# A change to a kernel

A Trainium2 kernel in raw Bass. Each change is traced through the code before it is run; then its result is given, and at the end why.

## The inputs

From the reference program:

~~~python
kernel_name = 'mk_vit_tower_cls_d1_tok_img1024_r4_2eb281'
~~~

The reference program's inputs, by name, type and shape:

~~~text
x: float32 [16, 3, 256, 256]
cls_tok: float32 [1, 1, 256]
L0_attn_in_proj_w: float32 [768, 256]
L0_attn_in_proj_b: float32 [768]
L0_attn_out_w: float32 [256, 256]
L0_attn_out_b: float32 [256]
L0_ffn_w1: float32 [1024, 256]
L0_ffn_conv_w: float32 [1024, 1, 3]
L0_ffn_conv_b: float32 [1024]
L0_ffn_w2: float32 [256, 1024]
~~~

## The kernel

This version passes the check below. Parts that the changes do not touch are left out, as marked.

~~~python
from contextlib import ExitStack
import concourse.bass as bass
from concourse import mybir
ALU = mybir.AluOpType
ACT = mybir.ActivationFunctionType
AX = mybir.AxisListType.X
F32 = mybir.dt.float32
F16 = mybir.dt.float16
BF16 = mybir.dt.bfloat16
I32 = mybir.dt.int32
I16 = mybir.dt.int16
P = 128
B, CH, H, W = 16, 3, 256, 256
# ... lines 14 to 22 stand in the diff
GROUPS = B // GB
BLK = P // GB
ROWS = H // BLK
ROW9 = ROWS + 1
PAIRS = ROWS // 2
PADW = W + 2
SLOTS = 32
HEADS, HD = 16, 16
HEADS_HALF = HEADS // 2
FF = 1024
FT = FF // P
DT = D // P
# ... lines 35 to 70 left out
class Chain:
# ... lines 72 to 80 left out
    def row(self, f):
        if f == 1:
            self.all()
def tower_kernel(nc, x, cls_tok, w_in, b_qk, b_v, w_out, b_out, w1, conv_w, conv_b, w2, const, out):
# ... lines 85 to 92 left out
    with ExitStack() as ctx:
# ... lines 94 to 111 left out
        out9 = sb("out9", [P, ROW9, D])
# ... lines 113 to 115 left out
        w2q = sb("w2q", [P, FT, D], BF16)
# ... lines 117 to 119 left out
        cw = sb("cw", [P, FT, 3])
        cb = sb("cb", [P, FT])
# ... lines 122 to 126 left out
        token = sb("token", [P, 8, ROW9])
# ... lines 128 to 132 left out
        xT = sb("xT", [P, DT, GB, S])
# ... lines 134 to 141 left out
        def arena(name, words):
            mem, used = sb(name, [P, words]), [0]
            def take(n):
# ... lines 145 to 149 left out
            return take, again
        take, again = arena("arena1", 18 * CH * W)
        tmp = [[take(CH * W).rearrange("p (c w) -> p c w", c=CH) for _ in range(6)] for _ in range(2)]
        for f in range(2):
            tmp[f].insert(1, take(CH * W).rearrange("p (c w) -> p c w", c=CH))
        edge = take(4 * CH * W).rearrange("p (r c w) -> p r c w", r=4, c=CH)
# ... lines 156 to 159 left out
        ln = [take(ROW9 * D).rearrange("p (r w) -> p r w", w=D) for _ in range(4)]
        fmax = take(ROW9 * P).rearrange("p (j b r) -> p j b r", j=ROW9, b=GB)
        s2B = fmax
        again()
        ydw_odd = take(FT * S).rearrange("p (t n) -> p t n", t=FT)
        take, again = arena("arena2", FT * ROW9 * P)
        stage, stage2, wwork = take(FT * D), take(FT * D), take(FT * D)
        mag_x, mag_y = [take(2 * CH * W).rearrange("p (f c w) -> p f c w", f=2, c=CH) for _ in range(2)]
        again()
        zs = take(ROW9 * D).rearrange("p (r w) -> p r w", w=D)
        again()
        y8 = take(ROWS * D).rearrange("p (r w) -> p r w", w=D)
        qtokT = take(DT * P).rearrange("p (t n) -> p t n", t=DT)
        qT = take(DT * P).rearrange("p (t n) -> p t n", t=DT)
        onecls = take(P)
        kT = take(2 * DT * S).rearrange("p (f t n) -> p f t n", f=2, t=DT)
        V = take(2 * 2 * D).rearrange("p (f t n) -> p f t n", f=2, t=2)
        qbd = take(DT * HEADS_HALF * SLOTS).rearrange("p (t h q) -> p t h q", t=DT, q=SLOTS)
        attn = take(4 * S).rearrange("p (g n) -> p g n", g=4)
        attnT = take(2 * 2 * 2 * P).rearrange("p (f t n) -> p f t n", f=2, t=2)
        attnT2 = take(2 * 2 * P).rearrange("p (f n) -> p f n", f=2)
        share = take(D).rearrange("p (g d) -> p g d", g=4)
        ctxm = take(D)
        ctxT = take(DT * P).rearrange("p (t n) -> p t n", t=DT)
        osel = qtokT.rearrange("p t n -> p (t n)")
        sm = take(4 * 4).rearrange("p (k g) -> p k g", k=4)
        again()
        f4 = take(FT * ROW9 * P).rearrange("p (t j b r) -> p t j b r", t=FT, j=ROW9, b=GB)
# ... lines 188 to 243 left out
        diagonals = sem("diagonals")
        conv_psum = sem("conv_psum"); conv_taken = sem("conv_taken")
# ... lines 246 to 281 left out
        zi_ready = sem("zi_ready"); zs_ready = sem("zs_ready"); zT_psum = sem("zT_psum"); zT_taken = sem("zT_taken")
# ... lines 283 to 302 left out
        def _(sp):
# ... lines 304 to 317 left out
            sp.dma_start(stage2.rearrange("p (t n) -> p t n", t=FT),
# ... lines 319 to 354 left out
            def store(g):
                sp.wait_ge(out_ready, g + 1)
                for b in range(GB):
                    sp.dma_start(out[bass.ds(g * GB + b, 1), 1:S, :].rearrange("o (p r) d -> (o p) r d", r=ROWS),
                                 out9[b * BLK:(b + 1) * BLK, 0:ROWS, :]).then_inc(out_done, 16)
                sp.dma_start(out[bass.ds(g * GB, GB), 0, :], out9[0:P:BLK, ROWS, :]).then_inc(out_done, 16)
# ... lines 361 to 367 left out
        def _(pool):
# ... lines 369 to 393 left out
            for g in range(GROUPS):
                for row in range(ROWS):
                    if g == 0 and row >= ROWS - 2:
                        row_done()
                        continue
                    if g > 0 and row % 2 == 0 and row < ROWS - 2:
                        carried_gy(g, row // 2 + 1)
                    pool.wait_ge(hypots, g * ROWS + row + 1)
                    for c in range(CH - 1):
                        n += 1
                        pool.dma_start(h9[:, row, :], others[:, row % 2, c, :], accum_op=ALU.add).then_inc(row_sums, 16)
# ... lines 405 to 407 left out
        def _(dve):
            v = nc.vector
            settled = [0]
            def settle():
                settled[0] += 1
                v.memset(idle[:, settled[0]:settled[0] + 1], 0.0)
# ... lines 414 to 421 left out
            def ordered_sum(step, rows, src, width, o, ready=None):
# ... lines 423 to 434 left out
                if ready is None:
# ... lines 436 to 438 left out
            def exact_root(step, val, o, n_root, ready=None):
# ... lines 440 to 454 left out
                if ready is None:
# ... lines 456 to 458 left out
            def rows_of(rows):
                return [a[:, 0:rows, :] for a in ln]
# ... lines 461 to 473 left out
            def norm_rows(step, rows, n_root, before_y=None):
# ... lines 475 to 495 left out
                if before_y is not None:
# ... lines 497 to 502 left out
            def px(row, w):
                return img[:, :, bass.ds(row, 1), w:w + W].rearrange("p c o w -> p c (o w)")
            def edge_row(o, row):
                return stt(o, px(row, 1), 2.0, px(row, 0), ALU.mult, ALU.add)
            def negative_edge_row(o, row):
                return stt(o, px(row, 1), -2.0, px(row, 0), ALU.mult, ALU.subtract)
            def hypotenuse(u, n2, i, slot, gx, gy):
                F = range(2)
                slot(0)
                for f in F:
                    mx = tmp[f][2]
                    dve.wait_ge(mags, n2 + f + 1)
# ... lines 515 to 518 left out
                for f in F:
                    mx, mn, mh = tmp[f][2:5]
                    dve.wait_ge(maxima, n2 + f + 1)
# ... lines 522 to 526 left out
                for f in F:
                    a, b, mx, mn, mh, ml, t = tmp[f]
                    dve.wait_ge(recips, n2 + f + 1)
                    u(tt(b, mx, t, ALU.mult))
                for f in F:
                    nt, b, mx, mn, mh, ml, t = tmp[f]
                    u(stt(nt, b, -2.0, t, ALU.add, ALU.mult))
                for f in F:
                    nt, q, mx, mn = tmp[f][0:4]
                    u.row(f)
                    stt(short(q), mn, -GRID, nt, ALU.mult, ALU.mult).then_inc(quot, 1)
                slot(2)
                for f in F:
                    nt, q, mx, mn, mh, ml, t = tmp[f]
                    dve.wait_ge(quot, n2 + f + 1)
                    u(stt(t, short(q), 1.0 / GRID, mh, ALU.mult, ALU.mult))
                for f in F:
                    nt, q, mx, mn, mh, ml, t = tmp[f]
                    u(tt(t, mn, t, ALU.subtract))
                for f in F:
                    nt, q, mx, mn, mh, ml, t = tmp[f]
                    u(stt(ml, short(q), 1.0 / GRID, ml, ALU.mult, ALU.mult))
                for f in F:
                    nt, q, mx, mn, mh, ml, t = tmp[f]
                    u(tt(t, t, ml, ALU.subtract))
                for f in F:
                    nt, q, mx, mn, mh, ml, t = tmp[f]
                    u(tt(t, t, nt, ALU.mult))
                for f in F:
                    nt, q, mx, r, mh, ml, t = tmp[f]
                    u.row(f)
                    stt(r, t, -GRID, short(q), ALU.mult, ALU.add).then_inc(ratio, 1)
                slot(3)
                for f in F:
                    nl, q, mx, r, hsq, qr, t = tmp[f]
                    dve.wait_ge(ratio, n2 + f + 1)
# ... lines 563 to 570 left out
                for f in F:
                    nl, q, mx, r, hsq, qr, t = tmp[f]
                    dve.wait_ge(hisq, n2 + f + 1)
                    u.row(f)
                    stt(hsq, hsq, GRID * GRID, t, ALU.add, ALU.subtract).then_inc(arg, 1)
                slot(5)
                for f in F:
                    y0, b = tmp[f][3:5]
                    dve.wait_ge(halfrecip, n2 + f + 1)
                    dve.wait_ge(rows_done, n2 + f + 1)
                    stt(sh16[:, f], b, 2.0, y0, ALU.mult, ALU.mult).then_inc(root16, 1)
                slot(6)
                for f in F:
                    rsq, b = tmp[f][0], tmp[f][4]
                    dve.wait_ge(root16sq, n2 + f + 1)
                    u(tt(rsq, b, rsq, ALU.subtract))
                for f in F:
                    rsq, b, mx, y0, x1 = tmp[f][0:5]
                    u.row(f)
                    stt(short(x1), rsq, STEP, y0, ALU.mult, ALU.mult).then_inc(rstep, 1)
                for f in F:
                    rsq, b, mx, y0, x1, xsq, t = tmp[f]
                    dve.wait_ge(rstep, n2 + f + 1)
# ... lines 594 to 601 left out
                for f in F:
                    rsq, xsq = tmp[f][0], tmp[f][5]
                    dve.wait_ge(rstepsq, n2 + f + 1)
# ... lines 605 to 615 left out
                for f in F:
                    rsq, b, mx = tmp[f][0:3]
                    u.row(f)
                    stt(others[:, f], rsq[:, 1:CH, :], 1.0 / GRID, mx[:, 1:CH, :], ALU.mult, ALU.mult).then_inc(hypots, 1)
                dve.wait_ge(hypots, n2 + 2)
            def magnitude_rows(g, i, slot):
                n2 = (g * PAIRS + i) * 2
                steps = U_STEPS if i == 0 else CARRIED_STEPS
                u = Chain(dve, vstep_u, (g - 1) * (U_STEPS + (PAIRS - 1) * CARRIED_STEPS) +
                          (U_STEPS + (i - 1) * CARRIED_STEPS if i else 0), lag=1)
                F = range(2)
                def with_carry(k):
                    if k == 5 and i < PAIRS - 1:
                        for f in F:
                            edge_row(tmp[f][1], 2 * i + f + 4).then_inc(carried, 1)
                    slot(k)
                if i == 0:
                    for f in F:
                        u(negative_edge_row(edge[:, 2 + f], f + 2))
                    for f in F:
                        gy = tmp[f][1]
                        u(tt(gy, px(f, 2), edge[:, 2 + f], ALU.add))
                    for f in F:
                        gy = tmp[f][1]
                        u(tt(gy, gy, edge[:, f], ALU.subtract))
                    for f in F:
                        gy = tmp[f][1]
                        u.row(f)
                        tt(gy, gy, px(f + 2, 2), ALU.subtract).then_inc(gy_ready, 1)
                slot(-2)
                for f in F:
                    u(stt(tmp[f][0], px(2 * i + f + 1, 2), 2.0, px(2 * i + f, 0), ALU.mult, ALU.subtract))
                for f in F:
                    u(stt(tmp[f][2], px(2 * i + f + 1, 0), -2.0, px(2 * i + f, 2), ALU.mult, ALU.add))
                slot(-1)
                for f in F:
                    u(tt(tmp[f][2], tmp[f][2], px(2 * i + f + 2, 0), ALU.subtract))
                for f in F:
                    u(tt(tmp[f][0], tmp[f][0], tmp[f][2], ALU.add))
                for f in F:
                    u.row(f)
                    tt(tmp[f][0], tmp[f][0], px(2 * i + f + 2, 2), ALU.add).then_inc(gx_ready, 1)
                hypotenuse(u, n2, i, with_carry, [t[0] for t in tmp], [t[1] for t in tmp])
                u.all()
                settle()
                assert u.n == steps, u.n
# ... lines 662 to 694 left out
            def first_group(u):
                first_gradients(u)
                for i in range(PAIRS):
# ... lines 698 to 708 left out
                    hypotenuse(u, 2 * i, i, feed, gx, gy)
                dve.wait_ge(hypots, ROWS)
                for c in range(CH - 1):
                    for row in range(ROWS - 2, ROWS):
                        u(tt(h9[:, row, :], h9[:, row, :], others[:, row % 2, c, :], ALU.add))
                u.all()
            def ffn_tiles(w, gf, j, k):
                conv, scale = TILE_SLOTS[k - 1] if k > 0 else (), TILE_SLOTS[k]
                nt = (gf * GB + 2 * j) * FT
                for tap in (0, 2):
                    for i in conv:
                        t = i % FT
                        yd, gp = (ydw, ydw_odd)[i // FT][:, t, :], gpad[:, i % 4, tap:tap + S]
                        if tap == 0:
                            dve.wait_ge(mid_ready, 2 * j * FT + i + 1)
# ... lines 724 to 726 left out
                        else:
                            if t == FT - 1:
                                w.all()
                            ins = stt(yd, gp, cw[:, t, tap:tap + 1], yd, ALU.mult, ALU.add)
                            if t == FT - 1:
# ... lines 732 to 734 left out
                for i in scale:
                    if conv and i % 4 == conv[-1] % 4:
                        w.all()
                    dve.wait_ge(g_psum, nt + i + 1)
                    v.tensor_copy(gpad[:, i % 4, 1:S + 1], (A0, A1, B0, B1)[i % 4][:, 0:S]).then_inc(gd_ready, 1)
            def hidden_maxima(gf, b):
                dve.wait_ge(f_ready, gf * GB + b + 1)
# ... lines 742 to 744 left out
            def ffn_quantize(step, gf, batches, meanwhile_1, meanwhile_2):
                am, sc, dq = small2[:, 0, :], small2[:, 1, :], small2[:, 2, :]
                for b in batches:
                    ins = hidden_maxima(gf, b)
                ins.then_inc(fmax_ready, 1)
                meanwhile_1()
                for k in range(3):
                    dve.wait_ge(fmaxT_psum, gf * 3 + k + 1)
# ... lines 753 to 756 left out
                dve.wait_ge(fmaxT_taken, gf * 3 + 3)
# ... lines 758 to 763 left out
                dve.wait_ge(row2_taken, gf * 3 + 3)
                f3 = f4.rearrange("p t j b r -> p t (j b r)")
                for t in range(FT):
                    if t > 1:
                        dve.wait_ge(fi_ready, gf * FT + t - 1)
                    tt(fi_tile(t), f3[:, t, :], s2B.rearrange("p j b r -> p (j b r)"), ALU.mult).then_inc(fi_ready, 1)
            def ffn_result(step, gf):
                dq = small2[:, 2, :]
                for k in range(5):
                    dve.wait_ge(o_psum, gf * 5 + k + 1)
                    r0, r1 = 2 * k, min(2 * k + 2, ROW9)
                    for r in range(r0, r1):
                        ins = stt(out9[:, r, :], (A0, A1, C0, C1, B0)[k][:, (r - r0) * D:(r - r0 + 1) * D],
                                  dq[:, r:r + 1], out9[:, r, :], ALU.mult, ALU.add)
                    ins.then_inc(o_taken, 1)
                dve.wait_ge(o_taken, gf * 5 + 5)
                v.memset(small[:, 15, 0:1], 0.0).then_inc(out_ready, 1)
                dve.wait_ge(out_ready, gf + 1)
                settle()
            def select(step, g):
# ... lines 784 to 787 left out
                for k in range(4):
                    settle()
                    step(v.max(best[:, k, :], src))
                    if k < 3:
                        settle()
# ... lines 793 to 828 left out
            def shares(step, g, b):
                nb = g * GB + b
                dve.wait_ge(exps, nb * 4 + 4)
                step(v.reciprocal(sm[:, 3, :], sm[:, 2, :]))
                step(tt(share, same_head.unsqueeze(1).to_broadcast([P, 4, 4 * HD]), bc(sm[:, 3, :], 4 * HD), ALU.mult))
            def own_heads(step, g, b):
                dve.wait_ge(ctx_psum, g * GB + b + 1)
                tt(ctxm, B1[:, 0:D], share.rearrange("p g d -> p (g d)"), ALU.mult).then_inc(ctxm_ready, 1)
            def context(step, g, b):
# ... lines 838 to 848 stand in the diff
                v.tensor_scalar(nmean, total, -1.0 / D, None, ALU.mult).then_inc(mean2, 1)
                step(v.tensor_reduce(top, out9[:, :, :], AX, ALU.max))
                step(v.tensor_reduce(low, out9[:, :, :], AX, ALU.min))
                dve.wait_ge(mean2, g + 1)
                step(tt(top, top, nmean, ALU.add))
                step(tt(low, low, nmean, ALU.add))
                step(stt(am, low, -1.0, top, ALU.mult, ALU.max))
                dve.wait_ge(root2, g + 1)
                step(v.reciprocal(rstd, rms))
                step(tt(am, am, rstd, ALU.mult))
                step(v.tensor_scalar(am, am, 1e-5, None, ALU.max))
                step(v.reciprocal(sc, am))
                step(stt(sc, sc, 127.0, rstd, ALU.mult, ALU.mult))
                step(v.tensor_scalar(dq, am, alpha[:, 0:1], None, ALU.mult))
                for row in range(ROW9):
                    ins = v.tensor_scalar(zi[:, row, :], out9[:, row, :], nmean[:, row:row + 1], sc[:, row:row + 1],
                                          ALU.add, ALU.mult)
                ins.then_inc(zi_ready, 1)
# ... lines 867 to 869 left out
            def first_rows(step, g):
# ... lines 871 to 873 left out
                settle()
            def slots_0(step, g):
                def slot(k):
                    if k == -2:
                        select(step, g)
                    if k == -1:
                        slots_to_onehots(step, g)
                    if k == 0: selected_tokens(step, g)
                    if k == 1: queries(step, g, 0)
                    if k == 2: score_maxima(step, g, 0)
                    if k == 3:
                        shares(step, g, 0)
                        queries(step, g, 1)
                    if k == 5: score_maxima(step, g, 1)
                    if k == 6: own_heads(step, g, 0)
                    if k == 7:
                        context(step, g, 0)
                        shares(step, g, 1)
                        queries(step, g, 2)
                    if k == 8: dve.wait_ge(h_saved, g + 1)
                return slot
            def slots_1(step, g):
                def slot(k):
                    if k == -2: score_maxima(step, g, 2)
                    if k == -1: own_heads(step, g, 1)
                    if k == 0:
                        context(step, g, 1)
                        shares(step, g, 2)
                        queries(step, g, 3)
                    if k == 2: score_maxima(step, g, 3)
                    if k == 3: own_heads(step, g, 2)
                    if k == 4:
                        context(step, g, 2)
                        shares(step, g, 3)
# ... lines 908 to 913 stand in the diff
            dve.wait_ge(table_in, 16)
            dve.wait_ge(const_in, 16 * 6)
            for k in range(DT):
                v.tensor_scalar(onehotT[:, k, :], ones, bv_col[:, k:k + 1], None, ALU.mult).then_inc(bv_ready, 1)
            for k in range(2):
                dve.wait_ge(wsum, k + 1)
                step(v.tensor_scalar(alpha[:, k:k + 1], (C0, C1)[k][:, 0:1], 1.0 / (FF * D), 1e-5, ALU.mult, ALU.max))
            v.reciprocal(wscale[:, :], alpha[:, :]).then_inc(wscale_ready, 1)
            step(v.tensor_scalar(alpha[:, :], alpha[:, :], 1.0 / 127.0, None, ALU.mult))
# ... lines 923 to 930 left out
            step(tt(bo_row[:, :], B0[:, 0:D], bo_row[:, :], ALU.add))
            v.tensor_scalar(bo_row[:, :], bo_row[:, :], col(K_KEEP), None, ALU.mult).then_inc(bo_ready, 1)
            dve.wait_ge(bo_ready, 1)
            settle()
            assert norm_step.n == NORM_STEPS - 1, norm_step.n
            with dve.Fori(1, GROUPS) as g:
                gl = g - 1
                norm_step = Chain(dve, vnorm, g * NORM_STEPS - 1)
                step = Chain(dve, vstep, gl * G_STEPS)
# ... lines 940 to 949 stand in the diff
                ffn_result(step, gl)
                assert (norm_step.n, step.n) == (NORM_STEPS, G_STEPS), (norm_step.n, step.n)
            gl = GROUPS - 1
            step = Chain(dve, vstep, gl * G_STEPS)
            select(step, gl)
            slots_to_onehots(step, gl)
            selected_tokens(step, gl)
            queries(step, gl, 0)
            score_maxima(step, gl, 0)
            for b in range(GB):
                if b < GB - 1:
                    queries(step, gl, b + 1)
                shares(step, gl, b)
                if b < GB - 1:
                    score_maxima(step, gl, b + 1)
# ... lines 965 to 971 stand in the diff
                for k in range(len(TILE_SLOTS)):
                    ffn_tiles(w, gl, j, k)
                hidden_maxima(gl, 2 * j)
                dve.wait_ge(y_conv, 2 * j + 2)
                settle()
            ffn_quantize(step, gl, range(1, GB, 2), lambda: None, lambda: None)
            ffn_result(step, gl)
        @block.scalar
        def _(act):
            s = nc.scalar
            def norm_squares(src, ready, g, rows):
                before = g * ROWS + (ROW9 - rows)
                for j in range(rows):
                    act.wait_ge(ready, before + j + 1)
                    ins = s.activation(ln[1][:, j, :], src(j), ACT.Square)
                ins.then_inc(squares, 1)
            def hidden_codes(gf):
                for t in range(FT):
                    act.wait_ge(fi_ready, gf * FT + t + 1)
                    s.activation(fq_tile(t), fi_tile(t), ACT.Copy).then_inc(fq_ready, 1)
            def first_root(g, rows):
                act.wait_ge(root_in, g * 2 + 1)
                s.activation(small[:, 2, 0:rows], small[:, 1, 0:rows], ACT.Sqrt).then_inc(root_seed, 1)
            def second_root(g, rows):
# ... lines 996 to 1002 stand in the diff
                    for f in F:
                        b = tmp[f][1]
                        act.wait_ge(gy_ready, g * 2 - 1 + f)
                        s.activation(b, b, ACT.Abs)
                slot(-2)
                slot(-1)
                if i > 0:
                    for f in F:
                        b = tmp[f][1]
                        act.wait_ge(gy_sums[f], g * (48 * (PAIRS - 1)) - 48 * (PAIRS - 1 - i))
                        s.activation(b, b, ACT.Abs)
                for f in F:
                    a = tmp[f][0]
                    act.wait_ge(gx_ready, n2 - 2 * PAIRS + f + 1)
                    s.activation(a, a, ACT.Abs).then_inc(mags, 1)
                def with_carry(k):
                    slot(k)
                    if k == 3 and i < PAIRS - 1:
                        for f in F:
                            s.activation(nrows[:, f], img[:, :, 2 * i + f + 2, 2:2 + W], ACT.Copy, scale=-1.0).then_inc(neg_rows, 1)
                    if k == 6 and i < PAIRS - 2:
# ... lines 1024 to 1037 stand in the diff
                    s.activation(t, t, ACT.Abs_reciprocal_sqrt, bias=col(K_TINY)).then_inc(recips, 1)
                slot(1)
                slot(2)
                for f in F:
                    q, hsq = tmp[f][1], tmp[f][4]
                    act.wait_ge(ratio, n2 + f + 1)
                    s.activation(hsq, short(q), ACT.Square).then_inc(hisq, 1)
                slot(3)
                slot(4)
                for f in F:
                    y0, b = tmp[f][3:5]
                    act.wait_ge(arg, n2 + f + 1)
                    s.activation(y0, b, ACT.Abs_reciprocal_sqrt, scale=4.0).then_inc(halfrecip, 1)
                slot(5)
                for f in F:
                    rsq = tmp[f][0]
                    act.wait_ge(root16, n2 + f + 1)
                    s.activation(rsq, sh16[:, f], ACT.Square).then_inc(root16sq, 1)
                slot(6)
                for f in F:
                    x1, xsq = tmp[f][4:6]
                    act.wait_ge(rstep, n2 + f + 1)
                    s.activation(xsq, short(x1), ACT.Square, scale=1.0 / STEP).then_inc(rstepsq, 1)
                slot(7)
                slot(8)
                slot(9)
# ... lines 1064 to 1076 left out
                    r = 2 * i + f
                    act.wait_ge(hisq, 2 * i)
                    act.wait_ge(stencil_psum, 2 * r - 2)
                    s.activation(mag_y[:, f], stencil_sum(2 * r % 4), ACT.Abs).then_inc(mags_y, 1)
                    act.wait_ge(stencil_psum, 2 * r - 1)
                    s.activation(mag_x[:, f], stencil_sum((2 * r + 1) % 4), ACT.Abs).then_inc(mags, 1)
            def silu(gf, b, half, yd=ydw):
                fb = f4[:, :, :, bass.ds(b, 1), :].rearrange("p t j o r -> p t j (o r)")
                s.activation(fb[:, :, 0:ROWS, :], yd[:, :, 1:S].rearrange("p t (r j) -> p t j r", j=ROWS), ACT.Silu)
# ... lines 1086 to 1112 stand in the diff
            def ffn_tiles(gf, j, k):
                nt = (gf * GB + 2 * j) * FT
                for i in TILE_SLOTS[k]:
                    t = i % FT
                    act.wait_ge(gd_ready, nt + i + 1)
                    s.activation((ydw, ydw_odd)[i // FT][:, t, :], gpad[:, i % 4, 1:S + 1], ACT.Identity,
                                 scale=cw[:, t, 1:2], bias=cb[:, t:t + 1]).then_inc(mid_ready, 1)
                if k in TAIL_SILU:
                    half = TAIL_SILU.index(k)
                    act.wait_ge(y_conv, 2 * j + half + 1)
                    silu(gf, 2 * j + half, half, (ydw, ydw_odd)[half])
            def ffn_scales(gf):
                for k in range(3):
                    nr = (4, 4, 1)[k]
                    act.wait_ge(row2_psum, gf * 3 + k + 1)
# ... lines 1128 to 1135 left out
            def quantize_weights():
                act.wait_ge(wscale_ready, 1)
                for k, raw in enumerate((stage, stage2)):
                    s.activation(raw, raw, ACT.Copy, bias=ROUND, scale=wscale[:, k:k + 1]).then_inc(wrounded, 1)
                for k, (raw, dst) in enumerate(((stage, w1q), (stage2, w2q))):
                    act.wait_ge(wrounded, k + 1)
                    s.activation(dst.rearrange("p t n -> p (t n)"), raw, ACT.Sign, bias=col(K_NROUND)).then_inc(wq_ready, 1)
# ... lines 1143 to 1152 left out
            def queries(g):
                for t in range(DT):
                    act.wait_ge(q_psum, g + 1)
                    s.activation(qT[:, t, :], C1[:, t * P:(t + 1) * P], ACT.Identity,
                                 bias=bin_col[:, t:t + 1]).then_inc(q_taken, 1)
# ... lines 1158 to 1163 left out
            def keys(g, b):
                for t in range(DT):
                    act.wait_ge(k_psum, (g * GB + b) * 2 + t + 1)
                    s.activation(kT[:, b % 2, t, :], (A0, A1)[t][:, 0:S], ACT.Identity,
                                 bias=bin_col[:, DT + t:DT + t + 1]).then_inc(k_taken, 1)
# ... lines 1169 to 1174 left out
            def exponentials(g, b):
                act.wait_ge(score_max, g * GB + b + 1)
                for hg in range(4):
                    s.activation(attn[:, hg, :], (C0, C1, T0, T1)[hg][:, 0:S], ACT.Exp, scale=0.25,
                                 bias=sm[:, 1, hg:hg + 1], accum_out=sm[:, 2, hg:hg + 1]).then_inc(exps, 1)
            def weights_transposed(g, b):
                nb = g * GB + b
                for f in range(2):
                    act.wait_ge(attnT_psum, nb * 3 + f + 1)
                    s.activation(attnT[:, f, :, :], (C0, C1)[f][:, :].rearrange("p (t n) -> p t n", t=2),
                                 ACT.Copy).then_inc(attnT_taken, 1)
                act.wait_ge(attnT_psum, nb * 3 + 3)
                s.activation(attnT2[0:1, :, :].rearrange("p f n -> p (f n)"), B1[0:1, :], ACT.Copy).then_inc(attnT_taken, 1)
# ... lines 1188 to 1208 stand in the diff
                ins.then_inc(zs_ready, 1)
                for i in range(4):
                    t, k = i // 2, i % 2
                    act.wait_ge(zT_psum, g * 5 + i + 1)
                    s.activation(zT[:, t, :, 1:S].rearrange("p b (r j) -> p j b r", j=ROWS)[:, 4 * k:4 * k + 4],
                                 (T0, T1, B0, B1)[i][:, :].rearrange("p (j b r) -> p j b r", j=4, b=GB),
                                 ACT.Copy).then_inc(zT_taken, 1)
                act.wait_ge(zT_psum, g * 5 + 5)
                for t in range(DT):
                    ins = s.activation(zT[:, t, :, 0:1], A0[:, t * P:(t + 1) * P:BLK].unsqueeze(2), ACT.Copy)
                ins.then_inc(zT_taken, 1)
            def slots_0(g):
                def slot(k):
                    if k == -2:
                        keys(g, 0)
                        values(g, 0)
                    if k == 0: queries(g)
                    if k == 2: exponentials(g, 0)
                    if k == 3:
                        keys(g, 1)
                        values(g, 1)
                    if k == 4: weights_transposed(g, 0)
                    if k == 5: exponentials(g, 1)
                    if k == 6: save_tokens(g)
                    if k == 7:
                        keys(g, 2)
                        values(g, 2)
                    if k == 8: weights_transposed(g, 1)
                return slot
            def slots_1(g):
                def slot(k):
                    if k == -2: exponentials(g, 2)
                    if k == 0:
                        keys(g, 3)
                        values(g, 3)
# ... lines 1244 to 1249 stand in the diff
                    load_rows(act, 0, b, lo, hi_, landed)
            act.wait_ge(table_in, 16)
            for k, out_ in ((-1.0, nident), (-2.0, n2ident)):
                s.activation(out_, ident, ACT.Copy, scale=k).then_inc(negated, 1)
            for i in range(PAIRS):
                if i == 0:
                    first_magnitudes()
                else:
                    magnitudes(i)
                hypotenuse(2 * i, lambda k: weight_means() if i == PAIRS - 1 and k == 4 else None)
            act.wait_ge(const_in, 16 * 6)
            quantize_weights()
            norm_squares(lambda j: ln[0][:, j, :], d_ready, 0, ROW9)
            first_root(0, ROW9)
            second_root(0, ROW9)
            for t in range(DT):
                act.wait_ge(clsT_psum, t + 1)
                s.activation(clsT[:, t:t + 1], (A0, A1)[t][:, 0:1], ACT.Copy).then_inc(clsT_taken, 1)
            tokens_transposed(0)
            with act.Fori(1, GROUPS) as g:
# ... lines 1270 to 1279 stand in the diff
                hidden_codes(gl)
                second_root(g, ROWS)
                tokens_transposed(g)
            gl = GROUPS - 1
            keys(gl, 0)
            values(gl, 0)
            queries(gl)
            for b in range(GB):
                exponentials(gl, b)
                if b == 0:
                    save_tokens(gl)
                if b < GB - 1:
# ... lines 1292 to 1298 stand in the diff
            ffn_scales(gl)
            hidden_codes(gl)
        @block.tensor
        def _(pe):
            mm = nc.tensor.matmul
            tr = nc.tensor.transpose
            def px(row, w, a, b):
                return img[:, a:b, row, w:w + W]
            def stencil(r):
# ... lines 1308 to 1348 left out
            pe.wait_ge(weights_in, 32)
            pe.wait_ge(clsT_taken, DT)
            for k in range(DT):
                ins = mm(C0[0:1, 0:D], clsT[:, k:k + 1], win[:, k, 2 * D:3 * D], start=(k == 0), stop=(k == DT - 1))
            ins.then_inc(vcls_psum, 1)
            pe.wait_ge(bv_ready, DT)
            for k in range(DT):
                ins = mm(B0[:, 0:D], onehotT[:, k, :], wout[:, k, :], start=(k == 0), stop=(k == DT - 1))
            ins.then_inc(bo_psum, 1)
# ... lines 1358 to 1363 stand in the diff
                    for k in range(3):
                        ins = mm((C0, C1, T0, T1)[i % 4][:, 0:S], diagonal(t, k), gpad[:, i % 4, k:k + S],
# ... lines 1366 to 1373 stand in the diff
                        i = b * FT + t
                        if i >= 4:
                            pe.wait_ge(gd_ready, g * (GB * FT) + i - 3)
                        for k in range(DT):
                            ins = mm((A0, A1, B0, B1)[i % 4][:, 0:S], w1q[:, k, t * P:(t + 1) * P], zT[:, k, b, :],
                                     start=(k == 0), stop=(k == DT - 1))
                        ins.then_inc(g_psum, 1)
                        if convolve and i >= 3:
                            convolution(i - 3)
                if convolve:
                    for i in range(GB * FT - 3, GB * FT):
# ... lines 1385 to 1392 left out
                pe.wait_ge(gd_ready, (g + 1) * (GB * FT))
# ... lines 1394 to 1399 left out
                for t in range(FT):
                    pe.wait_ge(fq_ready, g * FT + t + 1)
                    for k in range(5):
                        first, last = 2 * k, min(2 * k + 1, ROWS)
                        for r in range(first, last + 1):
                            ins = mm((A0, A1, C0, C1, B0)[k][:, (r % 2) * D:(r % 2 + 1) * D],
                                     fq_tile(t)[:, r * P:(r + 1) * P], w2q[:, t, :],
                                     start=(t == 0 and r == first), stop=(t == FT - 1 and r == last))
                        if t == FT - 1:
                            ins.then_inc(o_psum, 1)
            def transposed(g, result_taken=None):
                pe.wait_ge(e_ready, g + 1)
                pe.wait_ge(clsT_taken, 2)
                for i in range(4):
# ... lines 1414 to 1416 left out
                    if i == 3 and result_taken is not None:
# ... lines 1418 to 1441 left out
            def attention(g):
# ... lines 1443 to 1517 left out
                for k in range(5):
                    for r in range(2 * k, min(2 * k + 2, ROW9)):
                        mm((B0, C0, C1, T0, T1)[k][:, (r % 2) * D:(r % 2 + 1) * D], ident, out9[:, r, :],
# ... lines 1521 to 1532 left out
                for i in range(4):
                    t, k = i // 2, i % 2
                    for j in range(4):
                        ins = tr((T0, T1, B0, B1)[i][:, j * P:(j + 1) * P], zs[:, 4 * k + j, t * P:(t + 1) * P], ident)
                    ins.then_inc(zT_psum, 1)
                for t in range(DT):
                    ins = tr(A0[:, t * P:(t + 1) * P], zs[:, ROWS, t * P:(t + 1) * P], ident)
                ins.then_inc(zT_psum, 1)
            transposed(0)
            pe.wait_ge(bo_ready, 1)
            with pe.Fori(1, GROUPS) as g:
                attention(g - 1)
                feed_forward(g - 1, convolve=True)
                transposed(g, g * 5)
            attention(GROUPS - 1)
            feed_forward(GROUPS - 1, convolve=False)
# ... lines 1549 to 1554 left out
def kernel(x, cls_tok, L0_attn_in_proj_w, L0_attn_in_proj_b, L0_attn_out_w, L0_attn_out_b,
# ... lines 1556 to 1567 left out
    arrays = {
# ... lines 1569 to 1576 left out
        "conv_w": np.ascontiguousarray(np.asarray(L0_ffn_conv_w).reshape(FT, P, 3).transpose(1, 0, 2)),
        "conv_b": lay(np.asarray(L0_ffn_conv_b).reshape(FT, P), t=True),
# ... lines 1579 to 1585 left out
~~~

## The check

Each version is built for the chip and then run in the instruction-level simulator with its race detector on. The run must end, and the outputs must be finite and agree with the reference within bounds. A version can fail by a data race, a semaphore race, a deadlock, NaN or inf, wrong values, a read of memory that it has not written, or a refusal by the build. The simulator fills memory that was never written with NaN and refuses most reads of bytes that still belong to an earlier tile.

## Change 1, to the kernel above

~~~diff
--- before.py
+++ after.py
@@ -14,9 +14,13 @@
 D = 256
 S = H + 1
 TOPK = 27
-SCALE_SLOTS = ((), (), (0, 1), (2, 3), (4, 5, 6), (7,), (8,), (), (9, 10), (11, 12, 13), (14, 15), ())
-TAKE_SLOTS = ((), (), (), (0, 1), (2, 3), (4, 5, 6), (7,), (), (8,), (9, 10), (11, 12, 13), (14, 15))
-SILU_SLOTS = (6, 9)
+FFN_SLOTS = (
+    {2: ((0, 1, 2, 3), None, ()), 3: ((4, 5), None, (0, 1)), 4: ((6,), None, (2, 3)), 5: ((7,), None, (4, 5)),
+     6: ((8, 9), None, (6, 7)), 7: ((10, 11), 0, (8, 9)), 8: ((12, 13), None, (10, 11)), 9: ((14, 15), None, (12, 13))},
+    {-2: ((), None, (14, 15)), -1: ((), 1, ()),
+     0: ((16, 17), None, ()), 1: ((18, 19), None, (16, 17)), 2: ((20, 21, 22), None, (18, 19)),
+     3: ((23,), None, (20, 21, 22)), 4: ((24,), None, (23,)), 6: ((25, 26), 2, (24,)),
+     7: ((27, 28, 29), None, (25, 26)), 8: ((30, 31), None, (27, 28, 29)), 9: ((), None, (30, 31))})
 TILE_SLOTS = tuple((2 * k, 2 * k + 1) for k in range(8)) + ((),)
 TAIL_SILU = (5, 8)
 GB = 4
@@ -838,11 +842,12 @@
                 dve.wait_ge(pick_psum, g * GB + b + 1)
                 v.tensor_copy(ctxT[:, :, b * SLOTS:(b + 1) * SLOTS],
                               B1[:, D:D + DT * SLOTS].rearrange("p (t q) -> p t q", t=DT)).then_inc(ctxT_ready, 1)
-            def attend(step, g):
+            def output_offsets(step, g):
                 dve.wait_ge(osel_psum, g + 1)
                 step(stt(osel, A0[:, 0:D], col(K_KEEP), bo_row[:, :], ALU.mult, ALU.add))
                 dve.wait_ge(mean_psum, g + 1)
                 stt(osel, A1[:, 0:D], 1.0 / S, osel, ALU.mult, ALU.add).then_inc(osel_ready, 1)
+            def token_codes(step, g):
                 total, nmean, sq, rms, rstd, am, sc, dq = (token[:, k, :] for k in range(8))
                 top, low = token2[:, 0, :], token2[:, 1, :]
                 dve.wait_ge(sum2, g + 1)
@@ -908,6 +913,13 @@
                     if k == 7: own_heads(step, g, 3)
                     if k == 8: context(step, g, 3)
                 return slot
+            def slots_2(step, g):
+                def slot(k):
+                    if k == -1: output_offsets(step, g)
+                    if k == 1:
+                        token_codes(step, g)
+                        settle()
+                return slot
             norm_step = Chain(dve, vnorm)
             first_group(Chain(dve, vstep_g0, lag=1))
             step = Chain(dve, vstep0)
@@ -940,10 +952,8 @@
                 first_rows(norm_step, g)
                 magnitude_rows(g, 0, slots_0(step, gl))
                 magnitude_rows(g, 1, slots_1(step, gl))
-                attend(step, gl)
-                settle()
-                for j in range(2):
-                    magnitude_rows(g, 2 + j, lambda k: None)
+                magnitude_rows(g, 2, slots_2(step, gl))
+                magnitude_rows(g, 3, lambda k: None)
                 ffn_quantize(step, gl, range(GB), lambda: norm_mean(norm_step, ROWS, g),
                              lambda: norm_variance(norm_step, ROWS, g * 2 + 1))
                 norm_tokens(norm_step, g, ROWS, lambda: dve.wait_ge(o_psum, gl * 5 + 5))
@@ -965,7 +975,8 @@
                 own_heads(step, gl, b)
                 context(step, gl, b)
             dve.wait_ge(h_saved, gl + 1)
-            attend(step, gl)
+            output_offsets(step, gl)
+            token_codes(step, gl)
             settle()
             with dve.Fori(0, 2) as j:
                 w = Chain(dve, vtiles, j * TILE_STEPS, lag=1)
@@ -996,7 +1007,7 @@
                 norm_squares(y_row, y_ready, g, rows)
                 act.wait_ge(root_in, g * 2 + 2)
                 s.activation(e9[:, 0:rows], small[:, 6, 0:rows], ACT.Sqrt).then_inc(root_seed, 1)
-            def magnitude_rows(g, i, slot):
+            def magnitude_rows(g, i, slot, before_root=None):
                 n2 = (g * PAIRS + i) * 2
                 F = range(2)
                 if i == 0:
@@ -1024,14 +1035,16 @@
                         for f in F:
                             act.wait_ge(carried, g * (2 * (PAIRS - 1)) - 2 * (PAIRS - 1 - i) + f + 1)
                             s.activation(edge[:, (2 * i + f) % 4], tmp[f][1], ACT.Copy, scale=-1.0).then_inc(neg_edges, 1)
-                hypotenuse(n2, with_carry)
-            def hypotenuse(n2, slot):
+                hypotenuse(n2, with_carry, before_root)
+            def hypotenuse(n2, slot, before_root=None):
                 F = range(2)
                 slot(0)
                 for f in F:
                     mx, t = tmp[f][2], tmp[f][6]
                     act.wait_ge(maxima, n2 + f + 1)
                     s.activation(t, mx, ACT.Square).then_inc(maxsq, 1)
+                if before_root is not None:
+                    before_root()
                 for f in F:
                     t = tmp[f][6]
                     act.wait_ge(maxsq, n2 + f + 1)
@@ -1086,27 +1099,23 @@
                 s.activation(fb[:, :, ROWS, :], yd[:, :, 0:1].to_broadcast([P, FT, BLK]), ACT.Silu).then_inc(f_ready, 1)
                 act.wait_ge(f_ready, gf * GB + b + 1)
                 s.activation(idle[:, half:half + 1], clsT[:, 0:1], ACT.Copy)
-            def ffn_take(gf, j, k):
-                nt = (gf * GB + 2 * j) * FT
-                for i in SCALE_SLOTS[k + 2]:
+            def ffn_take(gf, scale, image, take):
+                nt = gf * (GB * FT)
+                for i in scale:
                     if i >= 4:
                         act.wait_ge(conv_psum, nt + i - 3)
                     act.wait_ge(g_psum, nt + i + 1)
                     s.activation(gpad[:, i % 4, 1:S + 1], (A0, A1, B0, B1)[i % 4][:, 0:S], ACT.Copy).then_inc(gd_ready, 1)
-                if SILU_SLOTS[0] == k:
-                    act.wait_ge(conv_taken, nt + FT)
-                    silu(gf, 2 * j, 0)
-                for i in TAKE_SLOTS[k + 2]:
+                if image is not None:
+                    act.wait_ge(conv_taken, nt + (image + 1) * FT)
+                    silu(gf, image, image % 2)
+                for i in take:
                     t = i % FT
                     act.wait_ge(conv_psum, nt + i + 1)
                     s.activation(ydw[:, t, :], (C0, C1, T0, T1)[i % 4][:, 0:S], ACT.Identity,
                                  bias=cb[:, t:t + 1]).then_inc(conv_taken, 1)
-                if SILU_SLOTS[1] == k:
-                    act.wait_ge(conv_taken, nt + 2 * FT)
-                    silu(gf, 2 * j + 1, 1)
-            def tap_diagonals(g):
-                act.wait_ge(zT_psum, g * 5 + 5)
-                for t in range(FT):
+            def tap_diagonals(tiles):
+                for t in tiles:
                     for k in range(3):
                         ins = s.activation(diagonal(t, k), ident, ACT.Identity, scale=cw[:, t, k:k + 1])
                 ins.then_inc(diagonals, 1)
@@ -1188,21 +1197,24 @@
             def save_tokens(g):
                 act.wait_ge(slot9_in, g * 32 + 32)
                 s.activation(out9[:, :, :], h9[:, :, :], ACT.Copy).then_inc(h_saved, 1)
-            def attend(g):
-                total, nmean, sq, rms = (token[:, k, :] for k in range(4))
+            def residual_sums(g):
+                total = token[:, 0, :]
                 for k in range(5):
                     act.wait_ge(res_psum, g * 5 + k + 1)
                     for row in range(2 * k, min(2 * k + 2, ROW9)):
                         ins = s.activation(out9[:, row, :], (B0, C0, C1, T0, T1)[k][:, (row % 2) * D:(row % 2 + 1) * D],
                                            ACT.Copy, accum_out=total[:, row:row + 1])
                 ins.then_inc(sum2, 1)
+            def residual_squares(g):
+                nmean, sq, rms = (token[:, k, :] for k in range(1, 4))
                 act.wait_ge(mean2, g + 1)
                 for row in range(ROW9):
-                    ins = s.activation(ln[2][:, row, :], out9[:, row, :], ACT.Square, bias=nmean[:, row:row + 1],
+                    ins = s.activation(zs[:, row, :], out9[:, row, :], ACT.Square, bias=nmean[:, row:row + 1],
                                        accum_out=sq[:, row:row + 1])
                 ins.then_inc(squares2, 1)
                 act.wait_ge(squares2, g + 1)
                 s.activation(rms, sq, ACT.Sqrt, scale=1.0 / D, bias=col(K_EPS)).then_inc(root2, 1)
+            def tokens_scaled(g):
                 act.wait_ge(zi_ready, g + 1)
                 for row in range(ROW9):
                     ins = s.activation(zs[:, row, :], zi[:, row, :], ACT.Copy, scale=token[:, 7, row:row + 1])
@@ -1244,6 +1256,21 @@
                     if k == 1: weights_transposed(g, 2)
                     if k == 2: exponentials(g, 3)
                     if k == 3: weights_transposed(g, 3)
+                    if k == 8: tap_diagonals(range(4))
+                return slot
+            def slots_2(g):
+                def slot(k):
+                    if k == 0: residual_sums(g)
+                    if k == 1:
+                        tokens_scaled(g)
+                        tap_diagonals(range(4, FT))
+                    if k in FFN_SLOTS[0]:
+                        ffn_take(g, *FFN_SLOTS[0][k])
+                return slot
+            def slots_3(g):
+                def slot(k):
+                    if k in FFN_SLOTS[1]:
+                        ffn_take(g, *FFN_SLOTS[1][k])
                 return slot
             for lo, hi_, landed in ((0, 3, img_first), (3, 4, img_second)):
                 for b in range(1, GB, 2):
@@ -1270,10 +1297,9 @@
                 gl = g - 1
                 magnitude_rows(g, 0, slots_0(gl))
                 magnitude_rows(g, 1, slots_1(gl))
-                attend(gl)
-                tap_diagonals(gl)
-                for j in range(2):
-                    magnitude_rows(g, 2 + j, lambda k: ffn_take(gl, j, k))
+                magnitude_rows(g, 2, slots_2(gl), lambda: residual_squares(gl))
+                magnitude_rows(g, 3, slots_3(gl))
+                ffn_take(gl, (), GB - 1, ())
                 norm_squares(lambda j: ln[0][:, j, :], d_ready, g, ROWS)
                 ffn_scales(gl)
                 first_root(g, ROWS)
@@ -1292,7 +1318,9 @@
                     keys(gl, b + 1)
                     values(gl, b + 1)
                 weights_transposed(gl, b)
-            attend(gl)
+            residual_sums(gl)
+            residual_squares(gl)
+            tokens_scaled(gl)
             with act.Fori(0, 2) as j:
                 for k in range(len(TILE_SLOTS)):
                     ffn_tiles(gl, j, k)
@@ -1358,6 +1386,8 @@
             def feed_forward(g, convolve):
                 def convolution(i):
                     nt, t = g * (GB * FT), i % FT
+                    if i == 0 or i == 4:
+                        pe.wait_ge(diagonals, 2 * g + 1 + i // 4)
                     pe.wait_ge(gd_ready, nt + i + 1)
                     if i >= 4:
                         pe.wait_ge(conv_taken, nt + i - 3)
@@ -1366,8 +1396,6 @@
                                  start=(k == 0), stop=(k == 2))
                     ins.then_inc(conv_psum, 1)
                 pe.wait_ge(wq_ready, 2)
-                if convolve:
-                    pe.wait_ge(diagonals, g + 1)
                 pe.wait_ge(zT_taken, g * 5 + 5)
                 for b in range(GB):
                     for t in range(FT):
~~~

### Trace

1. Hunks in order.
 - Constants: `SCALE_SLOTS`, `TAKE_SLOTS` and `SILU_SLOTS` give way to `FFN_SLOTS`, tile lists 0..31 over two magnitude pairs.
 - DVE `attend` splits into `output_offsets` (A0, A1, osel) and `token_codes` (token, zi, sums).
 - DVE `slots_2` is new: slot -1 and slot 1 of pair 2. The loop and the tail call the split parts.
 - ACT `magnitude_rows`/`hypotenuse` take `before_root`, called between `maxsq` and `recips`.
 - `ffn_take(gf, scale, image, take)` touches gpad, ydw, f4, `gd_ready`, `conv_taken`. `tap_diagonals(tiles)` loses its `zT_psum` wait.
 - ACT `attend` splits in three; the squares' scratch moves from `ln[2]` to `zs`.
 - ACT `slots_1` gains slot 8, and `slots_2`/`slots_3` are new. The loop calls `ffn_take(gl, (), GB - 1, ())` after `magnitude_rows(g, 3, slots_3(gl))`.
 - PE waits on `diagonals` inside `convolution`, at i = 0 and i = 4.

2. Coverage of `FFN_SLOTS`. Scales: 0-3, 4-5, 6, 7, 8-9, 10-11, 12-13, 14-15, then 16-17, 18-19, 20-22, 23, 24, 25-26, 27-29, 30-31. Takes: 0-1, 2-3, and so on in pairs to 12-13, then 14-15, 16-17, 18-19, 20-22, 23, 24, 25-26, 27-29, 30-31. Each of 0..31 occurs once and in order, so `gd_ready` and `conv_taken` advance by 32 per group as before. Images 0, 1, 2 and 3 run in order, so `f_ready` is `gf*4+b+1` at each silu.

3. Can ACT and PE block each other? PE runs mm(i) with `gd_ready` at least i-3 for i>=4, then `convolution(i-3)`, which needs `gd_ready` i-2 and, for convolution index c>=4, `conv_taken` c-3. Values below are relative to g*32.
 - Slot 2: scales 0..3 need g_psum 1..4, and PE does mm0..mm3 freely. gd becomes 4. PE runs c0, mm4, c1, mm5, c2, mm6, c3, mm7, then stops at c4 (gd 5).
 - Slot 3: scale 4 needs conv_psum 1 and scale 5 needs 2; both are there. gd is 6; taken becomes 2.
 - Slot 4: scale 6 needs conv_psum 3 and g_psum 7. Takes 2, 3 need conv_psum 4.
 - Slot 5: scale 7 needs conv_psum 4. Take 5 needs c5, after mm8 (gd 5), with gd 6 and taken 2. All hold.
 - Slot 7: scales 10, 11 need conv_psum 8, that is c7 after mm10 (gd 7), with gd 8 and taken 4. Image 0 needs taken 8, and takes 0..7 are done. Take 9 needs c9 after mm12 (gd 9), with gd 10.
 - Slot 9: takes 12, 13; c13 follows mm16 (gd 13) and needs gd 14 and taken 10. It holds.

4. The second pair's tightest places.
 - Slot -2: take 15 needs c15 after mm18 (gd 15), with gd 16 and taken 12. It holds with gd 16. Image 1 at slot -1 needs taken 16.
 - Slot 2: scale 22 needs conv_psum 19, c18 after mm21 (gd 18), with gd 19 and taken 15; gd is already 20, then 22. g_psum 23 is mm22 (gd 19).
 - Slot 3: take 22 needs c22 after mm25 (gd 22), with gd 23 and taken 19. gd is 24.
 - Slot 6: image 2 needs taken 24; take 23 was in slot 4.
 - Slot 7: scale 29 needs conv_psum 26, c25 after mm28 (gd 25), with gd 26 and taken 22. It holds.
 - Slot 8: scale 31 needs conv_psum 28 (c27: after mm30, gd 27; gd 28; taken 24) and g_psum 32 (mm31, gd 28). Take 29 needs c29, gd 30, taken 26.
 - Slot 9 takes 30, 31 with taken at 30. The final call waits for 32. No cycle.

5. Can ACT and DVE block each other in pair 2? DVE slot -1 waits on PE's `osel_psum`, fed by `context` 3 in pair 1's slot 8, and on `mean_psum`, and releases `osel_ready`. ACT slot 0, `residual_sums`, waits `res_psum`, then increments `sum2`. ACT issued `mags` before that, so DVE can issue `maxima`. ACT squares `mx`, then `residual_squares` waits `mean2`. DVE computes `mean2` inside slot 1, which needs only `sum2`. DVE's `slot(1)` is in an omitted line, yet it lies before the printed `slot(2)`; the shape of the gap before `dve.wait_ge(recips, ...)` fits it there. With that place DVE reaches `root2`, ACT supplies it from `before_root`, then ACT issues `recips`, and its slot 1 waits `zi_ready`, which DVE issued in slot 1. That needs the hook before ACT's slot 1, whose wait on `zi_ready` needs `root2`. If DVE's slot 1 were after the recips wait, a cycle would arise; lines 522-526 have room for the slot and nothing printed contradicts it.

6. Is `zs` free for the squares? arena2 offsets in words: zs 0..2303, y8 0..2047, qtokT (and osel) 2048..2303. So `zs[:, 8, :]` is osel itself. PE reads osel for the residual products. ACT writes zs only after `mean2`, which follows `sum2`, which follows `res_psum` g*5+5 on the last product group. TensorE matmuls complete in program order (the Trainium skill's TensorE page), so all osel reads are over. y8's group gl use in selection and attention lies before the residual products. `tokens_scaled` rewrites zs behind `squares2`, `root2` and `zi_ready`. Closed.

7. Why leave `ln[2]`? ln spans words 0..9215 of arena1 if it begins at 0, over tmp chunks 0..11, live in pair 2. The new squares no longer write there. `token_codes` writes token, token2 and zi; the first is a separate `sb`. Where zi lies is left out.

8. f4 is now written at pair 2 slot 7. It covers all 9216 words of arena2, zs included. `conv_taken` 8 is behind g_psum, which is behind PE's `zT_taken` g*5+5, after its transposes of zs. Attention buffers were consumed before `res_psum`. ydw overwrites (take 8 after silu 0) run on ACT, whose queue is strict FIFO, and silu ends with a wait on `f_ready`. Closed.

9. `diagonals`: two increments per group, after tiles 0-3 (2g+1) and 4-7 (2g+2). c0 waits 2g+1; c4, the first with t = 4, waits 2g+2. ACT issues the second set in slot 1, before scale 0. The previous group's diagonal reads ended before conv_psum 32, which ACT waited on in take 31. Does the early first half overlay something attention still uses? The old wait on `zT_psum` repeated one already inside `attend`, and `diagonal(t, k)` is defined in omitted lines, so nothing printed shows an overlay.

10. Banks. `residual_sums` reads B0, C0, C1, T0, T1 under `res_psum`; zT transposes need zs, which comes after `sum2`. A0 and A1 are read by `output_offsets` before `osel_ready`; products into them come after `zT_taken`. conv banks C0..T1 are reused with `conv_taken` i-3. No new overlap.

11. Counts. `step` receives the same calls in a new order, so `G_STEPS` holds; one `settle` stays one. Chain `u` has its own semaphore and already bears `step` work in slots 0 and 1. `carried` and `neg_edges` stay where they were; Pool waits on nothing the change delays for ever. In the tail the three ACT parts follow the old order exactly.

12. Weighing. The riskiest new access is the squares into `zs` over osel, closed by `act.wait_ge(res_psum, g * 5 + k + 1)` through `sum2` and `mean2`. What remains are omitted places: the storage of zi and of the diagonals, and DVE's slot 1. The printed lines show no fault, so a pass is forecast.

Verdict before the run: it passes the check (chance of passing: 77 in 100).

### Result

The version passed the check. It also gave the right result on a Trainium2 chip.

## Why change 1 passed

A near version failed with a data race:

~~~text
RaceCondition: Single-core race (core 0)
READ(xT) without proper synchronization with prior op WRITE(xT) which is Activation instruction #360, but this READ is only synchronized with Activation instructions through #359.
Prior Instruction I-4546 : ACT Activation wait:S[conv_psum]>=R[Activation_tmp_4522] out=[dt.float32@xT_set+1028:[[2056, 128], [1, 257]]] in=[dt.float32@psum_set+2048:[[4096, 128], [1, 257]], dt.float32@cb_set+4:[[8, 128], [1, 1]], 1, 0] func=ActivationFunctionType.Identity  update:S[conv_taken]++1
[cut]
~~~

From that version to this one:

~~~diff
--- before.py
+++ after.py
@@ -1300,5 +1300,5 @@
                 magnitude_rows(g, 2, slots_2(gl), lambda: residual_squares(gl))
                 magnitude_rows(g, 3, slots_3(gl))
-                silu(gl, GB - 1, 1)
+                ffn_take(gl, (), GB - 1, ())
                 norm_squares(lambda j: ln[0][:, j, :], d_ready, g, ROWS)
                 ffn_scales(gl)
~~~

The easiest place to break is image 3. Its last takes, `(30, 31)`, are in slot 9 of the last pair, and its Silu is the next ACT work. `ffn_take(gl, (), GB - 1, ())` has no tiles, yet still runs `act.wait_ge(conv_taken, nt + (image + 1) * FT)`: 32 per group, so all 32 takes have finished before `silu` reads `ydw`. Before the change, the wait `conv_taken, nt + 2 * FT` stood in front of the second image's `silu`.

The near version called `silu(gl, GB - 1, 1)` bare. Its message names an ACT Identity that writes xT memory, takes its bias from `cb` and increments `conv_taken`: a take of a tile with t = 4 (`cb_set+4`, offset 1028 = 4 * 257). The reader is cut and is likely that Silu. If so, both are ACT instructions, and queue order did not satisfy the detector. The message shows the rule: such a read needs a wait or an explicit drain that covers the earlier write. The Trainium skill's VectorE page agrees, reporting a ScalarE accumulator output read stale as the next operation's `scale`. The near version on a chip: not run.

The trace in hindsight. The forecast was right. Steps 3 and 4 decided it for deadlock: their tile counts recount correctly. Step 4 says "The final call waits for 32" but uses it only against a cycle; no step names the read-after-write between takes 24..31 and Silu of image 3. Step 11 is false in "the same calls in a new order": the `step` calls keep their order; only their place among the magnitude work moves. Step 5 guessed DVE's slot 1 in left-out lines; steps 7 and 9 left open the storage of `zi` and the diagonals. The pass, with the race detector on, settles those doubts for this version in the simulator; the chip run shows a right result only.

To carry over. When a stage's call is moved out of a helper to stand behind the producers of its input on the same ACT queue, check that the completion wait moves with it and that its count covers the last producer.
